# A change to a kernel

A Trainium2 kernel in raw Bass. Each change is traced through the code before it is run; then its result is given, and at the end why.

## The inputs

From the reference program:

~~~python
kernel_name = 'mk_prb_d4_jaxref_r8_e42a52'
~~~

The reference program's inputs, by name, type and shape:

~~~text
L0_attn_x: float32 [4, 512, 256]
L0_attn_A: float32 [256, 64]
L0_attn_B: float32 [256, 64]
L0_attn_C_w: float32 [256, 256]
L0_attn_C_b: float32 [256]
L0_attn_D_w: float32 [256, 256]
L0_attn_D_b: float32 [256]
L0_attn_log_delta: float32 [256]
L0_ffn_in_gamma: float32 [256]
L0_ffn_in_beta: float32 [256]
L0_ffn_agg_w: float32 [256, 256]
L0_ffn_agg_b: float32 [256]
L0_ffn_pn_gamma: float32 [256]
L0_ffn_pn_beta: float32 [256]
L0_ffn_d1_w: float32 [256, 1024]
L0_ffn_d1_b: float32 [1024]
L0_ffn_d2_w: float32 [1024, 256]
L0_ffn_d2_b: float32 [256]
L0_ffn_bc_w: float32 [256, 256]
L0_ffn_bc_b: float32 [256]
L0_ffn_gate_w: float32 [256, 256]
L0_ffn_gate_b: float32 [256]
L0_ffn_out_gamma: float32 [256]
L0_ffn_out_beta: float32 [256]
L1_ffn_gate_w: float32 [32, 256]
L1_ffn_gate_b: float32 [32]
L1_ffn_w_gate: float32 [32, 256, 128]
L1_ffn_b_gate: float32 [32, 128]
L1_ffn_w_up: float32 [32, 256, 128]
L1_ffn_b_up: float32 [32, 128]
L1_ffn_w_down: float32 [32, 128, 256]
L1_ffn_b_down: float32 [32, 256]
L2_attn_Wq: float32 [256, 1024]
L2_attn_Wk: float32 [256, 1024]
L2_attn_Wv: float32 [256, 2048]
L2_attn_Wg: float32 [256, 2048]
L2_attn_Ws: float32 [256, 1024]
L2_attn_Wo: float32 [2048, 256]
L2_attn_g_norm_weight: float32 [128]
L2_ffn_ln1_w: float32 [256]
L2_ffn_ln2_w: float32 [256]
L2_ffn_kv_d_w: float32 [256, 64]
L2_ffn_q_d_w: float32 [256, 64]
L2_ffn_k_u_w: float32 [64, 128]
L2_ffn_v_u_w: float32 [64, 256]
L2_ffn_q_u_w: float32 [64, 128]
L2_ffn_rope_k_w: float32 [256, 128]
L2_ffn_rope_q_w: float32 [64, 128]
L2_ffn_o_w: float32 [256, 256]
L2_ffn_sh_gate: float32 [256, 128]
L2_ffn_sh_up: float32 [256, 128]
L2_ffn_sh_down: float32 [128, 256]
L2_ffn_r_gate: float32 [7, 256, 128]
L2_ffn_r_up: float32 [7, 256, 128]
L2_ffn_r_down: float32 [7, 128, 256]
L2_ffn_router_w: float32 [256, 7]
L2_ffn_router_b: float32 [7]
L3_attn_qkv: float32 [256, 768]
L3_attn_o_proj: float32 [256, 256]
L3_attn_gamma: float32 [256]
L3_attn_beta: float32 [256]
L3_ffn_gate_w: float32 [256, 8]
L3_ffn_w0: float32 [8, 256, 512]
L3_ffn_w1: float32 [8, 256, 512]
L3_ffn_wo: float32 [8, 512, 256]
L3_ffn_decoder_segment_ids: int32 [4, 256]
L3_ffn_decoder_positions: int32 [4, 256]
~~~

## The kernel

This version passes the check below. Parts that the changes do not touch are left out, as marked.

~~~python
from contextlib import ExitStack
import numpy as np
import concourse.bass as bass
from concourse import mybir
F32 = mybir.dt.float32
ALU = mybir.AluOpType
ACT = mybir.ActivationFunctionType
AX = mybir.AxisListType
P = 128
ROW = 260
B, T, D = 4, 512, 256
TOK = B * T
# ... lines 13 to 18 stand in the diff
C_KEYS = C_COUNT + 32
C_SPARE = C_KEYS + 2
# ... lines 21 to 27 left out
class Steps:
    def __init__(self, eng, sem, base=0, total=None):
        self.eng, self.sem, self.base, self.total, self.n = eng, sem, base, total, 0
    def __call__(self, instruction):
        instruction.then_inc(self.sem, 1)
        self.n += 1
        self.eng.wait_ge(self.sem, self.base + self.n)
    def close(self):
        assert self.total is None or self.n == self.total, self.n
# ... lines 37 to 39 left out
class Stage:
    def __init__(self, nc, keep, scope, name):
        self.nc, self.keep, self.scope, self.name = nc, keep, scope, name
    def sem(self, name):
        handle = self.nc.alloc_semaphore(name=f"{self.name}_{name}")
        self.keep.append(handle)
        return handle
    def sb(self, name, shape):
        return self.scope.enter_context(self.nc.sbuf_tensor(f"{self.name}_{name}", shape, F32))
    def sb_parts(self, name, shape):
        r = mybir.dt.float32r
        return Split(*(self.scope.enter_context(self.nc.sbuf_tensor(f"{self.name}_{name}_{x}", shape, r))
                       for x in ("hi", "lo")))
    def ps(self, name, shape):
        return self.scope.enter_context(self.nc.psum_tensor(f"{self.name}_{name}", shape, F32))
class Split:
    def __init__(self, hi, lo):
        self.hi, self.lo = hi, lo
# ... lines 58 to 61 left out
        ins = pe.matmul(out, a, b, start=start and k == 0, stop=stop and k == 2, **kw)
# ... lines 63 to 77 left out
def col_group(t, g, p):
    return t[:].rearrange("d c (g q p) -> d c g q p", q=P, p=2)[:, :, g, :, p]
def setup(nc, st, core, dram, zeros, out_T, also_load):
    sem = st.sem
# ... lines 82 to 115 left out
    do(eng.scalar_tensor_tensor(out=var[:], in0=raw[:, :, 2], scalar=4.0 / D, in1=var[:],
                                op0=ALU.mult, op1=ALU.add))
    do(eng.scalar_tensor_tensor(out=var[:], in0=raw[:, :, 5], scalar=4.0 / D, in1=var[:],
                                op0=ALU.mult, op1=ALU.add))
# ... lines 120 to 124 left out
class Normalise:
    BANKS = 4
    BY_DVE = 0
    def __init__(self, st, core, src, tok_out, out_T, eps, rms=False, gain=None, shift=None, also_load=None, ring=4,
                 turned=None, parts=2, row=None, banks=None):
        self.core, self.src, self.tok_out, self.out_T, self.eps, self.rms = core, src, tok_out, out_T, eps, rms
        self.gain, self.shift, self.also_load, self.ring, self.parts = gain, shift, also_load, ring, parts
        self.PER = TILES // parts
        self.raw = st.sb("raw", [P, TILES, 6])
# ... lines 134 to 139 left out
            self.turned = st.ps("turned", [P, self.BANKS, 512]) if turned is None else turned
            banks = [self.turned[:, k, :] for k in range(self.BANKS)]
        self.banks = banks
# ... lines 143 to 145 left out
        self.rows_ready, self.rows_turned, self.rows_taken = (
            st.sem("rows_ready"), st.sem("rows_turned"), st.sem("rows_taken"))
        self.taken_by_dve = st.sem("taken_by_dve")
        self.n_gain = (gain is not None) + (shift is not None)
        self.do = None
    def row_of(self, t):
        return self.tok_out[:, t, :] if self.tok_out is not None else self.row[t % self.ring]
    def bank(self, t):
        return self.banks[t % len(self.banks)]
    def of(self, part):
        return range(part * self.PER, (part + 1) * self.PER)
    def sync(self, sp):
        for k, w in enumerate((self.gain, self.shift)):
            if w is not None:
                sp.dma_start(self.gs[:, k, :], in_chunks(w), allow_slow_non_contiguous=True).then_inc(self.gain_in, 16)
        if self.also_load is not None:
            self.also_load(sp)
    def part_stats(self, dve, part):
        raw, tiles = self.raw, slice(part * self.PER, (part + 1) * self.PER)
        if self.do is None:
            self.do = Steps(dve, self.dve_step)
        do = self.do
# ... lines 168 to 179 left out
        do(dve.scalar_tensor_tensor(out=x, in0=raw[:, tiles, 2], scalar=4.0 / D, in1=x, op0=ALU.mult, op1=ALU.add))
        do(dve.scalar_tensor_tensor(out=x, in0=raw[:, tiles, 5], scalar=4.0 / D, in1=x, op0=ALU.mult, op1=ALU.add))
# ... lines 182 to 198 left out
    def part_rows(self, dve, part):
        for t in self.of(part):
            self.tile_row(dve, t)
    def vector(self, dve):
        for part in range(self.parts):
            self.part_stats(dve, part)
        for part in range(self.parts):
            self.part_rows(dve, part)
    def part_power(self, pool, part):
        tiles = slice(part * self.PER, (part + 1) * self.PER)
        pool.wait_ge(self.var_ready, part + 1)
        pool.tensor_tensor(self.rstd[:, tiles], self.var[:, tiles], self.core.consts[:, C_HALF:C_HALF + self.PER],
                           ALU.pow).then_inc(self.rstd_ready, 1)
    def gpsimd(self, pool):
        for part in range(self.parts):
            self.part_power(pool, part)
    def tile_turn(self, pe, t):
        pe.wait_ge(self.rows_ready, t + 1)
        before, by_act = t - len(self.banks), TILES - self.BY_DVE
        if before >= by_act:
            pe.wait_ge(self.taken_by_dve, before - by_act + 1)
        elif before >= 0:
            pe.wait_ge(self.rows_taken, before + 1)
        for c in range(DC):
            ins = pe.transpose(self.bank(t)[:, c * P:(c + 1) * P], self.row_of(t)[:, c * P:(c + 1) * P], self.core.ident)
        ins.then_inc(self.rows_turned, 1)
    def tensor(self, pe, behind=None):
        for t in range(TILES):
            self.tile_turn(pe, t)
            if behind is not None and t >= 2:
                pe.wait_ge(self.rows_taken, t - 1)
                behind(t - 2)
        if behind is not None:
            for t in range(TILES - 2, TILES):
                pe.wait_ge(self.rows_taken, t + 1)
                behind(t)
    def tile_out(self, act, t):
        act.wait_ge(self.rows_turned, t + 1)
        out, turned = col_group(self.out_T, t // 2, t % 2), self.bank(t)[:, 0:D]
        if not self.n_gain:
            act.activation(out, turned.rearrange("p (c q) -> p c q", c=DC), ACT.Copy).then_inc(self.rows_taken, 1)
# ... lines 240 to 246 left out
        ins.then_inc(self.rows_taken, 1)
# ... lines 248 to 256 left out
    def last_tiles_out(self, dve):
        dve.wait_ge(self.gain_in, 16 * self.n_gain)
        for t in range(TILES - self.BY_DVE, TILES):
            dve.wait_ge(self.rows_turned, t + 1)
            out = col_group(self.out_T, t // 2, t % 2)
            for c in range(DC):
                ins = dve.tensor_scalar(out[:, c, :], self.bank(t)[:, c * P:(c + 1) * P], self.gs[:, 0, c:c + 1],
# ... lines 264 to 302 stand in the diff
        block.vector(n.vector)
        block.gpsimd(n.gpsimd)
        block.tensor(n.tensor)
        block.scalar(n.scalar)
class MixWeights:
    HIDDEN = 1024
    def __init__(self, st, dram):
        self.dram, HC = dram, self.HIDDEN // P
        self.c, self.d, self.g, self.agg, self.bc = (st.sb(n, [P, DC, D]) for n in ("w_c", "w_d", "w_g", "w_agg", "w_bc"))
        self.up, self.down = st.sb("w1", [P, DC, self.HIDDEN]), st.sb("w2", [P, HC, D])
        self.cols, self.b1, self.rows = st.sb("cols", [P, 5, DC]), st.sb("b1", [B, self.HIDDEN]), st.sb("rows", [B, 6, D])
        self.ab, self.out_norm = st.sb("ab", [P, 2, DC, 64]), st.sb("out_norm", [P, 2, D])
        self.proj_in, self.small_in, self.agg_in, self.mlp_in, self.out_in = (st.sem(n) for n in (
            "proj_w_in", "small_in", "agg_w_in", "mlp_w_in", "out_norm_in"))
        self.SMALL = 16 * 14
    def load(self, sp):
        dram = self.dram
# ... lines 320 to 324 left out
        for k, n in enumerate(("in_gamma", "in_beta", "agg_b", "pn_gamma", "pn_beta", "d2_b")):
            sp.dma_start(self.rows[:, k, :], on_all_partitions(dram["L0_ffn_" + n], B)).then_inc(self.small_in, 16)
# ... lines 327 to 335 left out
def layer0_mix(nc, st, core, w, gsT, gateT, last_rows, also_store):
    sem = st.sem
    HC = w.HIDDEN // P
    KS = 4
    cols, rows, ab = w.cols, w.rows, w.ab
# ... lines 341 to 344 left out
    raw, mean, var, rstd = st.sb("traw", [B, 6]), st.sb("tmean", [B, 1]), st.sb("tvar", [B, 1]), st.sb("trstd", [B, 1])
# ... lines 346 to 348 left out
    turned, hidden_turned, to_all, out_rows = pS[:, 0:DC * B], pS[:, 8:8 + HC * B], pS[:, 48:48 + DC * B], pS[0:B, 256:512]
# ... lines 350 to 557 left out
    sem = st.sem
# ... lines 559 to 562 left out
    raw = st.sb("raw", [P, TILES, 6])
# ... lines 564 to 642 left out
class Attention1:
    HD, H2, PAD = 16, 8, 32
    def __init__(self, st, core, slots, bank4):
        HD, H2, PAD = self.HD, self.H2, self.PAD
        self.core, self.slots = core, slots
        self.keys, self.e = st.sb("keys", [P, 2, DC, P]), st.sb("e", [P, 2, H2, P])
        self.vals, self.sums = st.sb("vals", [P, 2, H2, PAD]), st.sb("sums", [P, 2, DC, P])
        self.inv, self.part = st.sb("inv", [P, 2, H2]), st.sb("part", [P, 2, H2, HD])
        self.ps = bank4[:].rearrange("q j (p c k) -> q j p c k", p=2, c=DC)
        self.po = st.ps("out", [P, 2, 2, DC, P])
        (self.ones, self.keys_ready, self.vals_ready, self.scores_ready, self.exp_ready, self.masked, self.summed,
         self.sums_copied, self.out_ready, self.inv_ready, self.scaled, self.tile_done) = (st.sem(n) for n in (
             "ones keys_ready vals_ready scores_ready exp_ready masked summed sums_copied out_ready inv_ready scaled "
             "tile_done").split())
    def own(self, t, p):
        return t.rearrange("q (h two d) -> q h two d", two=2, d=self.HD)[:, :, p, :]
    def sync(self, sp):
        self.slots.load_rest(sp)
    def gpsimd(self, pool):
        pool.memset(self.vals[:], 1.0).then_inc(self.ones, 1)
    SENT = 8
# ... lines 664 to 668 left out
        def scores(g, p, first=False):
# ... lines 670 to 693 left out
        scores(0, 0, first=True)
# ... lines 695 to 707 left out
        core, HD = self.core, self.HD
# ... lines 709 to 744 left out
        core, HD, H2 = self.core, self.HD, self.H2
# ... lines 746 to 772 left out
class AbcWeights:
    WQ, WV = 3 * DC * P, 3 * DC * P + 2 * DC * 2 * P
    WC = WV + 2 * D
    def __init__(self, st, dram, raw):
        self.dram, self.PV = dram, 2 * P
        self.raw, self.parts = raw, st.sb_parts("w", [P, 2, self.WC])
        self.arrived, self.hi_ready, self.split = [st.sem("w0_in"), st.sem("w1_in")], st.sem("w_hi"), st.sem("w_split")
# ... lines 780 to 785 left out
    def load(self, sp, slot, hp):
        for k, n in enumerate(("Ws", "Wq", "Wk")):
            sp.dma_start(self.qks(self.raw, slot)[:, k, :, :],
                         in_chunks(self.dram["L2_attn_" + n])[:, :, bass.ds(hp * P, P)]
                         ).then_inc(self.arrived[slot], 16)
        for k, n in enumerate(("Wv", "Wg")):
            sp.dma_start(self.vg(self.raw, slot)[:, k, :, :],
                         in_chunks(self.dram["L2_attn_" + n])[:, :, bass.ds(hp * self.PV, self.PV)]
                         ).then_inc(self.arrived[slot], 16)
        sp.dma_start(self.out(self.raw, slot), in_chunks(self.dram["L2_attn_Wo"])[:, bass.ds(hp * 2, 2), :]
                     ).then_inc(self.arrived[slot], 16)
# ... lines 797 to 803 stand in the diff
    PER = 2 * B
    ROUNDS = HP // 2
    ones = core.consts[:, C_ONE:C_ONE + 1].to_broadcast([P, T])
    w_raw, w_in_parts, w_out, w_qks, w_vg, load = w.raw, w.parts, w.out, w.qks, w.vg, w.load
# ... lines 808 to 811 left out
    v, gate = (st.sb(n, [P, 2, NCH, PV]) for n in ("v", "gate"))
    sm, am = st.sb("sm", [P, 2, NCH, P]), st.sb("am", [P, 2, NCH, P])
# ... lines 814 to 819 left out
    on = st.sb("on", [P, 2, NCH, DV])
# ... lines 821 to 825 left out
    pc = st.ps("pc", [P, T])
# ... lines 827 to 839 left out
    BEFORE = {"s": ("gate_ready", 2, 0, 0), "k": ("k_tok_ready", 1, 0, 0), "q": ("hv_step", 3, 0, 0),
              "v0": ("s_clipped", 1, 1, 1), "v1": ("k_copied", 1, 1, 1), "g0": ("q_copied", 1, 1, 1),
              "g1": ("v_copied", 2, 1, 1), "kt": ("v_copied", 2, 2, 1), "et": ("gate_ready", 2, 1, 1)}
    per_unit = {"v_copied": 2, "gate_ready": 2, "hv_step": 3, "v_ready": 2, "g_ready": 2, "tanh_ready": 2, "r_ready": 2}
    def bank(name):
# ... lines 845 to 850 stand in the diff
    heads8 = lambda a: a.rearrange("t c (h m) -> t (c h) m", h=2)
    def gated_by(k):
        return gate[:, k % 2].rearrange("t c (h v) -> t c h v", h=2)
    def split_in(u, k):
        return {1: (1, (u - k) * (96 // PER) + 96), 5: (0, (u - k) * (96 // PER) + 192)}.get(k)
    def last_round(u):
        return isinstance(u, int) and u >= PER * (ROUNDS - 1)
    def rounds(eng, unit):
        for u in range(ROUNDS * PER):
            unit(u, u % PER, u == 0, u == ROUNDS * PER - 1)
    with nc.Block() as block:
        @block.sync
# ... lines 863 to 868 stand in the diff
                    load(sp, slot, i * 2 + slot)
            rn.sync(sp)
            sp.wait_ge(w_split, HP * B)
            w2.load(sp)
        @block.gpsimd
        def _(pool):
            def rest_of_weights(slot, n):
                pool.wait_ge(w_hi, n)
                pool.tensor_tensor(w_in_parts.lo[:, slot, :], w_raw[:, slot, :],
                                   w_in_parts.hi[:, slot, :].bitcast(F32), ALU.subtract).then_inc(w_split, B)
            def unit(u, k, first, last):
# ... lines 880 to 888 left out
                pool.wait_ge(s["rstd_ready"], u + 1)
                pool.wait_ge(s["gate_ready"], 2 * (u + 1))
# ... lines 891 to 896 stand in the diff
        def _(pe):
            def ring_free(name, u):
                by, per, step, own = BEFORE[name]
                if own or u:
                    pe.wait_ge(s[by], per * u + step)
# ... lines 902 to 912 left out
            def project_tokens(name, half, u, k):
# ... lines 914 to 916 left out
                for t in range(2):
                    at = b * T + (2 * half + t) * P
# ... lines 919 to 930 left out
            def scores(u, k):
# ... lines 932 to 935 left out
                for c in range(NCH):
                    for h in range(2):
                        rows, cols = slice(DK * h, DK * h + DK), slice(c * P, (c + 1) * P)
                        ins = pe.matmul(pst[:, h, c, :], kT[rows, k % 2, cols], qT[rows, k % 2, cols],
                                        start=True, stop=True)
                ins.then_inc(s["scores_ready"], 1)
# ... lines 942 to 947 stand in the diff
                    for h in range(2):
                        m = slice(DK * h, DK * h + DK)
                        ins = pe.matmul(pc[m, c * DK:(c + 1) * DK], k_tok[:, k % 2, c, m], e_tok[:, k % 2, c, m],
# ... lines 951 to 1000 left out
            def weights(u, k):
# ... lines 1002 to 1004 left out
                for c in range(NCH):
                    for h in range(2):
                        rows, cols = slice(DK * h, DK * h + DK), slice(c * P, (c + 1) * P)
# ... lines 1008 to 1010 left out
                for c in range(1, NCH):
                    for h in range(2):
                        rows = slice(DK * h, DK * h + DK)
# ... lines 1014 to 1022 left out
            def part(steps, u, k):
# ... lines 1024 to 1032 left out
            def unit(u, k, first, last):
# ... lines 1034 to 1046 left out
                if not first:
                    emit(u - 1, (k - 1) % PER)
                project("g0")
# ... lines 1050 to 1056 stand in the diff
            pe.wait_ge(s["gate_ready"], 2 * HP * B)
            for t in rn.of(0):
                rn.tile_turn(pe, t)
            turn_out(HP * B - 1)
            emit(HP * B - 1, PER - 1)
# ... lines 1062 to 1064 left out
        def _(act):
            act.preload_act_table(ACT.Exp)
            act.wait_ge(s["once_in"], 16)
            def split_weights(slot, loads):
                act.wait_ge(w_in[slot], loads)
                act.activation(w_in_parts.hi[:, slot, :], w_raw[:, slot, :], ACT.Copy).then_inc(w_hi, B)
            def copy(ready, n, out, in_, done, **kw):
                act.wait_ge(s[ready], n)
                act.activation(out, in_, ACT.Copy, **kw).then_inc(s[done], 1)
# ... lines 1074 to 1089 left out
            def emit(u):
                act.wait_ge(s["o_turned"], u + 1)
                act.activation(oT.hi[:], pde[:], ACT.Copy, scale=gnorm[:, 0:1]).then_inc(s["oT_ready"], 1)
            def unit(u, k, first, last):
                n, kn = u + 1, (k + 1) % PER
                if not last:
                    project_e(n, kn)
# ... lines 1097 to 1102 stand in the diff
                act.activation(ex[:], lg[:], ACT.Exp).then_inc(s["ex_ready"], 1)
                if not last:
                    project_v(n, kn, 1)
# ... lines 1106 to 1112 stand in the diff
                        i = h * NCH + c
                        act.activation(sq[:, h, c, :], pov[:, h, c, :], ACT.Square, accum_out=ms[:, i:i + 1]
# ... lines 1115 to 1132 left out
        def _(dve):
# ... lines 1134 to 1138 left out
            def project_k(u, k):
                dve.wait_ge(s["k_ready"], u + 1)
                dve.tensor_copy(kT[:, k % 2], bank("k")[:]).then_inc(s["k_copied"], 1)
# ... lines 1142 to 1188 left out
            def split_out(u):
                dve.wait_ge(s["oT_ready"], u + 1)
                dve.scalar_tensor_tensor(out=oT.lo[:], in0=pde[:], scalar=gnorm[:, 0:1], in1=oT.hi[:].bitcast(F32),
                                         op0=ALU.mult, op1=ALU.subtract).then_inc(s["oT_split"], 1)
            def emit(u, k):
                dve.wait_ge(s["y_ready"], u + 1)
                b = k % B
                x = core.x[:, 4 * b:4 * b + 4, :]
# ... lines 1197 to 1202 stand in the diff
                if not last:
                    project_s(n, kn)
                if not first:
                    gated(u - 1)
                if not last:
# ... lines 1208 to 1213 left out
                dve.tensor_tensor(lgT[:], pc[:], rT[:, k % 2], ALU.mult).then_inc(s["lgT_ready"], 1)
# ... lines 1215 to 1225 left out
                do = Steps(dve, s["den_step"], 2 * u, 2)
                do(dve.reduce_sum(den[:], heads8(ex[:]), AX.X))
                do(dve.reciprocal(den[:], den[:]))
                do.close()
                dve.tensor_tensor(heads8(wt[:]), heads8(ex[:]), den[:].unsqueeze(2).to_broadcast([P, 8, DK]),
# ... lines 1231 to 1252 stand in the diff
            rn.part_stats(dve, 1)
            gated(HP * B - 1)
            split_out(HP * B - 1)
            rn.part_rows(dve, 1)
            emit(HP * B - 1, PER - 1)
class Attention2Weights:
    def __init__(self, st, dram, row):
        LAT = 64
        at = 0
# ... lines 1262 to 1277 left out
    def load(self, sp):
        for dst, src in self.loads:
            sp.dma_start(dst, src).then_inc(self.loaded, 16)
def layer2_attention(nc, st, core, dram, aT, w, also_load):
    sem = st.sem
    H, LAT, HD = 16, 64, 16
    G = 4 * B
    VW = HD + 1
# ... lines 1286 to 1322 left out
        for pair in range(2):
# ... lines 1324 to 1637 left out
    s.gate, s.up, s.down = dram["L1_ffn_w_gate"], dram["L1_ffn_w_up"], dram["L1_ffn_w_down"]
# ... lines 1639 to 1646 left out
    s.gate, s.up, s.down, s.down_b = dram["L2_gate"], dram["L2_up"], dram["L2_down"], None
# ... lines 1648 to 1653 left out
    s.gate, s.up, s.down, s.down_b = dram["L3_ffn_w0"], dram["L3_ffn_w1"], dram["L3_ffn_wo"], None
# ... lines 1655 to 1658 left out
    def __init__(self, st, spec):
        self.spec = spec
        self.w, self.bias = st.sb("router_w", [P, DC, 32]), st.sb("router_b", [P, spec.routed])
        self.loaded, self.padded = st.sem("router_in"), st.sem("router_padded")
    def load(self, sp):
        sp.dma_start(self.w[:, :, 0:self.spec.routed], in_chunks(self.spec.router)).then_inc(self.loaded, 16)
        sp.dma_start(self.bias[:], on_all_partitions(self.spec.router_bias, P)).then_inc(self.loaded, 16)
    def gpsimd(self, pool):
        pool.memset(self.w[:, :, self.spec.routed:32], 0.0).then_inc(self.padded, 1)
def experts(nc, st, core, spec, aT, router, also_load):
    sem = st.sem
    E = spec.experts
    I = spec.gate.shape[2]
    MC = I // P
    U = 4 if MC == 1 else 2
    ROUNDS = E // U
    BLOCKS = TB
    assert TOK == BLOCKS * 512 and ROUNDS > 1 and E % U == 0
    PER = BLOCKS * MC
    STEPS = U * PER
    LAG = 3 if spec.kind == "swiglu" else 2
# ... lines 1680 to 1682 left out
    PIECES = WC // PIECE
# ... lines 1684 to 1688 left out
    raw, hidden = st.sb("raw", [P, 2, 512]), st.sb_parts("hidden", [P, RING, 512])
# ... lines 1690 to 1692 left out
        gate, up = st.sb("gate", [P, 2, 512]), st.sb("up", [P, 2, 512])
# ... lines 1694 to 1701 left out
    def load(sp, u, e):
        for view, src, pattern in ((gate_w, spec.gate, "e (c p) i -> p (e c) i"),
                                   (up_w, spec.up, "e (c p) i -> p (e c) i"),
                                   (down_w, spec.down, "e (m p) d -> p (e m) d")):
            sp.dma_start(view(w_raw, u), src[bass.ds(e, 1)].rearrange(pattern, p=P)).then_inc(w_in[u], 16)
# ... lines 1707 to 1719 left out
        for half in range(2):
# ... lines 1721 to 1728 left out
    py = st.ps("py", [P, 2, 4, D])
    g_ready, u_ready, g_taken, u_taken = (sem(n) for n in ("g_ready", "u_ready", "g_taken", "u_taken"))
    silu_ready, up_clipped = sem("silu_ready"), sem("up_clipped")
    raw_ready, hi_ready, hidden_ready = sem("raw_ready"), sem("hi_ready"), sem("hidden_ready")
    y_ready, y_taken = sem("y_ready"), sem("y_taken")
    R, K = spec.routed, spec.top
# ... lines 1735 to 1737 left out
    weight, hit, total = st.sb("weight", [P, TILES, K]), st.sb("hit", [P, TILES, R]), st.sb("total", [P, TILES])
    a_hi, lo_by_dve, lo_by_pool, step, picked, sigmoid_done = (sem(n) for n in (
        "a_hi", "lo_by_dve", "lo_by_pool", "step", "picked", "sigmoid_done"))
    turned_ready, turned_copied, products = sem("turned_ready"), sem("turned_copied"), sem("products")
    HALF = TILES // 2
    turned, turned_sb = ([t[:, h, 0:2 * P] for h in range(2)] for t in (pu, raw))
# ... lines 1744 to 1752 left out
        do = Steps(dve, step)
# ... lines 1754 to 1786 left out
        first = LAG if U == 2 else 0
        step = 3 if PIECES > 1 else 1
# ... lines 1789 to 1797 left out
    with nc.Block() as block:
# ... lines 1799 to 1928 left out
        def _(dve):
# ... lines 1930 to 1958 left out
            def rest_of_hidden(i, k):
                dve.wait_ge(y_ready, i * STEPS + k + 1)
                dve.wait_ge(hi_ready, i * STEPS + k + 1)
                dve.tensor_tensor(hidden.lo[:, k % RING, :], raw[:, k % 2, :], hidden.hi[:, k % RING, :].bitcast(F32),
                                  ALU.subtract).then_inc(hidden_ready, 1)
# ... lines 1964 to 1973 left out
            def body(i, first, last):
                for k in range(STEPS + (LAG + 1 if last else 0)):
# ... lines 1976 to 1979 left out
                    if not (first and k <= behind) and k - 1 - behind < STEPS:
                        rest_of_hidden(i, k - 1 - behind)
                    done = k - LAG - 1
                    if done % MC == MC - 1 and not (first and done < 0):
                        weigh(i, done // MC)
# ... lines 1985 to 1991 stand in the diff
        rows = self.blocks * P
        self.xs = nc.dram_tensor(layer + "_slots_in", [rows, ROW], F32).ap()
        self.ys = nc.dram_tensor(layer + "_pairs_out", [PAIR_ROWS + self.K * TOK, D], F32).ap()
        self.cleared, self.scattered, self.loaded = st.sem("cleared"), st.sem("scattered"), st.sem("loaded")
        self.router_in, self.ROUTER = st.sem("router_in"), 16 * (1 + (spec.router_bias is not None))
    def clear(self, sp, zeros):
        for rows, zero in self.clearings(zeros):
# ... lines 1999 to 2005 stand in the diff
        self.owner = st.sb("owner", [P, self.blocks])
        self.to_row = st.scope.enter_context(st.nc.sbuf_tensor(st.name + "_to_row", [P, self.blocks], u32))
        self.router = st.sb("router_w", [P, DC, self.E])
        self.router_b = st.sb("router_b", [P, self.E]) if self.spec.router_bias is not None else None
# ... lines 2010 to 2013 left out
    def scatter(self, pool, core, first, end):
        for n in range(first, end):
            k, t = n // TILES, n % TILES
            pool.indirect_dma_start(self.xs[:, :], bass.IndirectOffsetOnAxis(ap=self.row_of[:, k, t:t + 1], axis=0),
                                    core.rows[:, t, :], None).then_inc(self.scattered, 16)
# ... lines 2019 to 2026 left out
        do(dve.scalar_tensor_tensor(out=spare[:], in0=marks[:, :, 0], scalar=0.0,
                                    in1=core.consts[:, C_SLOT + blocks.start:C_SLOT + blocks.stop],
                                    op0=ALU.is_equal, op1=ALU.mult))
        do(dve.tensor_tensor(self.to_row[:, blocks], turn[:], spare[:], ALU.add))
    def pair_rows(self, t):
        return self.ys[PAIR_ROWS:PAIR_ROWS + self.K * TOK, :].rearrange("(k t q) d -> t q k d", k=self.K, t=TILES)[t]
class Slots1(Slots):
# ... lines 2034 to 2039 left out
    def place(self, st):
        E, I = self.E, self.I
# ... lines 2042 to 2053 left out
    def load_first(self, sp):
# ... lines 2055 to 2060 left out
        spec = self.spec
# ... lines 2062 to 2077 left out
        self.gate, self.up = (st.sb(n, [P, self.E, DC * self.I]) for n in ("gate_w", "up_w"))
        self.down = st.sb("down_w", [P, self.E, self.MC * D])
        self.LOADED = 16 * (2 * DC + self.MC)
    def load(self, sp):
        self.load_router(sp)
        for to, src, chunks in ((self.gate, self.spec.gate, DC), (self.up, self.spec.up, DC),
                                (self.down, self.spec.down, self.MC)):
            for c in range(chunks):
                sp.dma_start(to[:].rearrange("p e (c n) -> p e c n", c=chunks)[:, :, c, :],
                             src[:, c * P:(c + 1) * P, :].rearrange("e p n -> p e n")).then_inc(self.loaded, 16)
def slots_route(nc, st, core, r, aT, norm, beside=None, weights=None, send=None, then=None):
    sem = st.sem
    spec, E, K, NB = r.spec, r.E, r.K, r.blocks
# ... lines 2091 to 2108 left out
    at = scratch("at", E * TILES).rearrange(by_expert, e=E)
# ... lines 2110 to 2124 left out
        turned, turned_sb = sofar_bank[:, 0:2 * P], scratch("turned", 2 * P)
# ... lines 2126 to 2130 left out
    with nc.Block() as block:
# ... lines 2132 to 2226 left out
        def _(dve):
            norm.vector(dve)
            do = Steps(dve, s["step"])
# ... lines 2230 to 2278 left out
            for k in range(K):
                do(dve.tensor_tensor(mine, hit[:, k], by_tiles, ALU.mult))
                do(dve.reduce_sum(slot[:, k, :], mine, AX.X))
                dve.tensor_copy(r.row_of[:, k, :], slot[:, k, :]).then_inc(s["slots_ready"], 1)
# ... lines 2283 to 2296 left out
            dve.wait_ge(s["act_done"], 1 + (r.cw is not None))
# ... lines 2298 to 2300 left out
            if r.cw is not None:
                both = member
                do(dve.tensor_tensor(both, hit[:, 0], hit[:, 1], ALU.add))
                for k in range(2, K):
                    do(dve.tensor_tensor(both, both, hit[:, k], ALU.add))
                do(dve.tensor_tensor(member, member, total[:].unsqueeze(2).to_broadcast([P, TILES, E]), ALU.mult))
                do(dve.tensor_tensor(r.cw[:], r.cw[:], member, ALU.mult))
# ... lines 2308 to 2315 stand in the diff
                if k:
                    dve.wait_ge(added, 2 * r.K * g + 2 * (k - 1) + t % 2 + 1)
                dve.scalar_tensor_tensor(out=core.x[:, t, :], in0=landed[:, t, k, :], scalar=r.weight[:, t, k:k + 1],
                                         in1=core.x[:, t, :], op0=ALU.mult, op1=ALU.add).then_inc(added, 1)
def slots_experts(nc, st, core, r):
    sem = st.sem
    spec, E, K, I, NB = r.spec, r.E, r.K, r.I, r.blocks
# ... lines 2323 to 2340 left out
    landed = r.gate_up[:].rearrange("p (t e) c k i -> p t (e c k i)", t=TILES)[:, :, 0:K * D].rearrange(
        "p t (k d) -> p t k d", k=K)
    px, pgu = st.ps("px", [P, 2, 512]), st.ps("pgu", [P, 2, 512])
    ph, py = st.ps("ph", [P, 2, 512]), st.ps("py", [P, 2, 512])
# ... lines 2345 to 2349 left out
    back_in = [sem(f"back_in{g}") for g in range(GROUPS)]
    with nc.Block() as block:
        @block.sync
        def _(sp):
            sp.wait_ge(r.scattered, 16 * r.PAIRS)
            for c in range(CHUNKS):
# ... lines 2356 to 2359 left out
                for k in range(n):
                    some = CH // n
                    sp.dma_start(xb[:, c % XR, k * some:(k + 1) * some],
                                 r.xs[(c * CH + k * some) * P:(c * CH + (k + 1) * some) * P, :].rearrange(
# ... lines 2364 to 2370 stand in the diff
            pe.wait_ge(r.loaded, r.LOADED)
            def turn_x(i):
# ... lines 2373 to 2414 left out
            for half in range(2):
                for i in range(2):
                    for j in range(STRIPS):
                        rows, q = slice(E * j, E * j + E), 2 * half + i
# ... lines 2419 to 2486 left out
        def _(dve):
# ... lines 2488 to 2526 left out
            for i in range(NP + 1):
# ... lines 2528 to 2530 left out
                    hide(i - 1)
                if i < NP:
# ... lines 2533 to 2539 stand in the diff
    RING = 4
    xb = st.sb("xb", [P, RING, 1, ROW])
# ... lines 2542 to 2545 left out
    landed = r.gate[:].rearrange("p (t e) (k d) -> p t (e k) d", t=TILES // 2, d=D).rearrange(
        "p g (t k) d -> p (g t) k d", t=2)
    pg, pu = st.ps("pg", [P, 2, 512]), st.ps("pu", [P, 2, 512])
    px, ph, py = st.ps("px", [P, 512]), st.ps("ph", [P, 512]), st.ps("py", [P, 2, 512])
# ... lines 2550 to 2552 left out
    back_in, out_stored = [sem(f"back_in{g}") for g in range(GROUPS)], sem("out_stored")
    with nc.Block() as block:
        @block.sync
        def _(sp):
# ... lines 2557 to 2564 left out
            for t in range(TILES):
                sp.dma_start(landed[:, t], r.pair_rows(t)).then_inc(back_in[t // 2], 16)
            for g in range(GROUPS):
                sp.wait_ge(s["added"], 2 * K * (g + 1))
# ... lines 2569 to 2579 left out
        def _(pe):
# ... lines 2581 to 2590 left out
            def gate(b, e):
# ... lines 2592 to 2687 left out
    def __init__(self, st, dram):
        self.dram = dram
        self.qkvT, self.o = st.sb("qkvT", [P, 3 * DC, D]), st.sb("o_w", [P, DC, D])
        self.qk, self.vo = self.qkvT[:, 0:DC], self.o[:]
        self.loaded, self.ready, self.copied = st.sem("loaded"), st.sem("w_ready"), st.sem("w_copied")
    def load(self, sp):
        sp.dma_start(self.qkvT[:], in_chunks(self.dram["L3_qkvT"])).then_inc(self.loaded, 16)
        sp.dma_start(self.o[:], in_chunks(self.dram["L3_attn_o_proj"])).then_inc(self.loaded, 16)
    def tensor(self, pe, banks):
        pe.wait_ge(self.loaded, 32)
        for bank, left, right in ((banks[0], self.qkvT[:, 0:DC], self.qkvT[:, DC:2 * DC]),
                                  (banks[1], self.qkvT[:, 2 * DC:3 * DC], self.o)):
            for c in range(DC):
                for k in range(DC):
                    ins = pe.matmul(bank[:, c * D:(c + 1) * D], left[:, k, c * P:(c + 1) * P], right[:, k, :],
                                    start=(k == 0), stop=(k == DC - 1))
            ins.then_inc(self.ready, 1)
# ... lines 2705 to 2710 left out
def layer3_attention(nc, st, core, weights, aT, slots, sent):
# ... lines 2712 to 2725 left out
    with nc.Block() as block:
# ... lines 2727 to 2828 left out
        def _(dve):
# ... lines 2830 to 2852 left out
            for b in range(B):
                if b + 1 < B:
                    copy_v(b + 1)
                dve.wait_ge(s["turned"], 3 * b + 2)
# ... lines 2857 to 2859 left out
                dve.wait_ge(s["turned"], 3 * b + 3)
# ... lines 2861 to 2870 left out
def build(nc, dram, out):
    with ExitStack() as keep:
        core, used, lasting = Core(), [], []
        def resident(name, shape):
            return keep.enter_context(nc.sbuf_tensor(name, shape, F32))
# ... lines 2876 to 2881 stand in the diff
        core.neg = core.consts[:, C_NEG:C_NEG + P]
        core.blk = core.consts[:, C_BLK:C_BLK + P]
        def run(name, f, *args, **kw):
            with ExitStack() as scope:
                f(nc, Stage(nc, used, scope, name), core, *args, **kw)
        def channel_major(scope, layer):
            return scope.enter_context(nc.sbuf_tensor(f"{layer}_xnT", [P, DC, TOK], F32))
        if 0 in LAYERS:
            with ExitStack() as scope:
# ... lines 2891 to 2896 stand in the diff
                run("s", setup, dram, zeros, core.xnT, w0.load)
                gsT, gateT, last_rows = st.sb("gsT", [P, DC, TOK]), st.sb("gateT", [P, DC, TOK]), st.sb("last", [B, D])
                run("m0", layer0_mix, w0, gsT, gateT, last_rows, lambda sp: (r1.clear(sp, zeros), r3.clear(sp, zeros)))
                run("j0", layer0_join, w0, gsT, gateT)
        if 1 in LAYERS:
            with ExitStack() as scope:
                r1.place(Stage(nc, used, scope, "f1"))
                with ExitStack() as inner:
                    core.xnT = channel_major(inner, "l1")
                    norm1 = Normalise(Stage(nc, used, inner, "n1"), core, core.x, core.xn, core.xnT, 1e-5,
                                      also_load=r1.load_first)
# ... lines 2908 to 2910 left out
        if 2 in LAYERS:
            release(nc, used)
            with ExitStack() as scope:
                st = Stage(nc, used, scope, "l2")
                aT = st.sb("aT", [P, DC, TOK])
                router2 = Router2(st, layer2_spec(dram))
                with ExitStack() as inner:
                    raw = Stage(nc, used, inner, "a2").sb("w_raw", [P, 2, AbcWeights.WC])
                    w2 = Attention2Weights(Stage(nc, used, inner, "b2"), dram, raw[:].rearrange("p s n -> p (s n)"))
# ... lines 2920 to 2927 stand in the diff
                release(nc, used)
                r3.place(Stage(nc, used, scope, "f3"))
                with ExitStack() as inner:
                    with ExitStack() as routing:
                        xnT = channel_major(routing, "l3")
                        norm3 = Normalise(Stage(nc, used, routing, "n3"), core, core.x, core.xn, xnT, 1e-5,
                                          also_load=r3.load)
# ... lines 2935 to 2938 left out
                        SENT = TILES // 4
# ... lines 2940 to 2999 left out
def kernel(**inputs):
# ... lines 3001 to 3004 left out
    dram = {n: nc.dram_tensor(n + "_dram", a.shape, mybir.dt.from_np(a.dtype), kind="ExternalInput").ap()
# ... lines 3006 to 3010 left out
~~~

## The check

Each version is built for the chip and then run in the instruction-level simulator with its race detector on. The run must end, and the outputs must be finite and agree with the reference within bounds. A version can fail by a data race, a semaphore race, a deadlock, NaN or inf, wrong values, a read of memory that it has not written, or a refusal by the build. The simulator fills memory that was never written with NaN and refuses most reads of bytes that still belong to an earlier tile.

## Change 1, to the kernel above

~~~diff
--- before.py
+++ after.py
@@ -13,6 +13,7 @@
 TILES = TOK // P
 DC = D // P
 GROUPS = TILES // 2
+SOON = TILES // 2
 TB = T // P
 NEG = -1e30
 C_ID, C_TRI, C_NEG, C_BLK, C_EVEN, C_HALF, C_ONE, C_COUNT = 0, 128, 256, 384, 512, 514, 530, 531
@@ -264,39 +265,75 @@
                                         self.gs[:, 1, c:c + 1], ALU.mult, ALU.add)
             ins.then_inc(self.taken_by_dve, 1)
 class NormaliseSplit(Normalise):
-    BEHIND, AT = 3, 8
-    def __init__(self, st, core, src, tok_out, dst, eps, w):
-        Normalise.__init__(self, st, core, src, tok_out, None, eps, also_load=w.load_first)
-        self.dst, self.w, self.hi_out = dst, w, st.sem("hi_out")
+    BEHIND = 3
+    def __init__(self, st, core, src, tok_out, dst, eps, w, late):
+        Normalise.__init__(self, st, core, src, tok_out, None, eps, parts=B, banks=[None] * self.BANKS)
+        self.dst, self.w, self.late, self.hi_out = dst, w, late, st.sem("hi_out")
+    def sync(self, sp):
+        self.w.load(sp, 0, 0)
+        self.late.load(sp, 0)
+        self.w.load(sp, 1, 1)
+    def gpsimd(self, pool):
+        for part in range(SOON // self.PER):
+            self.part_power(pool, part)
+    def tensor(self, pe):
+        for t in range(SOON):
+            self.tile_turn(pe, t)
+    def tile_rest(self, dve, t):
+        lo, hi = (col_group(x, t // 2, t % 2) for x in (self.dst.lo, self.dst.hi))
+        dve.tensor_tensor(lo, self.bank(t)[:, 0:D].rearrange("p (c q) -> p c q", c=DC), hi.bitcast(F32),
+                          ALU.subtract).then_inc(self.rows_taken, 1)
+    def tile_hi(self, act, t):
+        act.wait_ge(self.rows_turned, t + 1)
+        act.activation(col_group(self.dst.hi, t // 2, t % 2),
+                       self.bank(t)[:, 0:D].rearrange("p (c q) -> p c q", c=DC), ACT.Copy).then_inc(self.hi_out, 1)
     def vector(self, dve):
-        for part in range(self.parts):
+        for part in range(SOON // self.PER):
             self.part_stats(dve, part)
-        for t in range(TILES + self.BEHIND):
-            if t < TILES:
+        for t in range(SOON + self.BEHIND):
+            if t < SOON:
                 self.tile_row(dve, t)
             if t >= self.BEHIND:
-                n = t - self.BEHIND
-                dve.wait_ge(self.hi_out, n + 1)
-                lo, hi = (col_group(x, n // 2, n % 2) for x in (self.dst.lo, self.dst.hi))
-                dve.tensor_tensor(lo, self.bank(n)[:, 0:D].rearrange("p (c q) -> p c q", c=DC), hi.bitcast(F32),
-                                  ALU.subtract).then_inc(self.rows_taken, 1)
+                dve.wait_ge(self.hi_out, t - self.BEHIND + 1)
+                self.tile_rest(dve, t - self.BEHIND)
         w = self.w
         dve.wait_ge(w.hi_ready, B)
         dve.tensor_tensor(w.parts.lo[:, 0, :], w.raw[:, 0, :], w.parts.hi[:, 0, :].bitcast(F32), ALU.subtract
                           ).then_inc(w.split, B)
     def scalar(self, act):
         w = self.w
-        for t in range(TILES):
-            if t == self.AT:
-                act.wait_ge(w.arrived[0], 96)
-                act.activation(w.parts.hi[:, 0, :], w.raw[:, 0, :], ACT.Copy).then_inc(w.hi_ready, B)
-            act.wait_ge(self.rows_turned, t + 1)
-            act.activation(col_group(self.dst.hi, t // 2, t % 2),
-                           self.bank(t)[:, 0:D].rearrange("p (c q) -> p c q", c=DC), ACT.Copy).then_inc(self.hi_out, 1)
+        for t in range(SOON):
+            self.tile_hi(act, t)
+        act.wait_ge(w.arrived[0], 96)
+        act.activation(w.parts.hi[:, 0, :], w.raw[:, 0, :], ACT.Copy).then_inc(w.hi_ready, B)
+    def use_bank(self, bank):
+        self.banks = [bank[:, k * D:(k + 1) * D] for k in range(2)]
+    def late_pair(self, batch, half):
+        first = batch * self.PER + 2 * half
+        return range(first, first + 2)
+    def late_turn(self, pe, batch, half):
+        for t in self.late_pair(batch, half):
+            pe.wait_ge(self.rows_ready, t + 1)
+            pe.wait_ge(self.rows_taken, t - t % 2)
+            for c in range(DC):
+                ins = pe.transpose(self.bank(t)[:, c * P:(c + 1) * P], self.row_of(t)[:, c * P:(c + 1) * P],
+                                   self.core.ident)
+            ins.then_inc(self.rows_turned, 1)
+    def late_hi(self, act, batch, half):
+        act.wait_ge(self.rows_turned, self.late_pair(batch, half).stop)
+        for t in self.late_pair(batch, half):
+            self.tile_hi(act, t)
+    def late_rest(self, dve, batch, half):
+        pair = self.late_pair(batch, half)
+        dve.wait_ge(self.hi_out, pair.stop)
+        for t in pair:
+            self.tile_rest(dve, t)
 def normalise(nc, st, core, *args, **kw):
     in_stage(nc, Normalise(st, core, *args, **kw))
-def normalise_split(nc, st, core, *args):
-    in_stage(nc, NormaliseSplit(st, core, *args))
+def normalise_split(nc, st, core, n):
+    turned = st.ps("turned", [P, n.BANKS, 512])
+    n.banks = [turned[:, k, :] for k in range(n.BANKS)]
+    in_stage(nc, n)
 def in_stage(nc, n):
     with nc.Block() as block:
         block.sync(n.sync)
@@ -797,7 +834,7 @@
     def load_first(self, sp):
         for slot in range(2):
             self.load(sp, slot, slot)
-def layer2_abc(nc, st, core, dram, a, w, aT, w2):
+def layer2_abc(nc, st, core, dram, a, w, aT, w2, norm):
     sem = st.sem
     HP, DK, DV, NCH = 8, 64, 128, TB
     PV = 2 * DV
@@ -845,6 +882,12 @@
         return ring[BANK[name]]
     def chunks(a):
         return a.rearrange("t (c m) -> t c m", c=NCH)
+    norm.use_bank(pc[:])
+    late = norm.late
+    late.places += [x.rearrange("p a n -> p (a n)").rearrange("p (k d) -> p k d", d=D) for x in (
+        v[:, 1], gate[:, 1], am[:].rearrange("p h c q -> p h (c q)"), on[:].rearrange("p h c v -> p h (c v)"))]
+    def late_batch(u):
+        return u + 2 if u + 2 < B else None
     pst = pab[:].rearrange("j h (c t) -> j h c t", c=NCH)
     pov = pde[:].rearrange("t h (c v) -> t h c v", c=NCH)
     pyy = pab[:].rearrange("t b (c v) -> t (b c) v", v=PV)
@@ -863,6 +906,7 @@
         def _(sp):
             sp.dma_start(gnorm[:], dram["L2_attn_g_norm_weight"].unsqueeze(1),
                          allow_slow_non_contiguous=True).then_inc(s["once_in"], 16)
+            late.load(sp, 1)
             for i in range(1, ROUNDS):
                 for slot in range(2):
                     sp.wait_ge(s["y_ready"], (i - 1) * PER + (slot + 1) * B)
@@ -891,6 +935,10 @@
                 pool.tensor_tensor(gated_by(k), gated_by(k),
                                    rstd[:].rearrange("t (h c) -> t c h", h=2).unsqueeze(3).to_broadcast(
                                        [P, NCH, 2, DV]), ALU.mult).then_inc(s["gr_ready"], 1)
+            late.add_second(pool, 0)
+            norm.part_power(pool, 2)
+            late.add_second(pool, 1)
+            norm.part_power(pool, 3)
             rounds(pool, unit)
             rn.part_power(pool, 1)
         @block.tensor
@@ -942,6 +990,8 @@
             def chunk_sums(u, k):
                 pe.wait_ge(s["k_tok_ready"], u + 1)
                 pe.wait_ge(s["e_tok_ready"], u + 1)
+                if u and late_batch(u - 1) is not None:
+                    pe.wait_ge(norm.rows_taken, (late_batch(u - 1) + 1) * norm.PER)
                 if not (isinstance(u, int) and u == 0):
                     pe.wait_ge(s["wT_ready"], u)
                 for c in range(3):
@@ -1050,7 +1100,12 @@
                 turn_w(u)
                 project("g1")
                 weights(u, k)
+                batch = late_batch(u)
+                if batch is not None:
+                    norm.late_turn(pe, batch, 0)
                 project("kt et")
+                if batch is not None:
+                    norm.late_turn(pe, batch, 1)
                 ov(u, k)
             part("s q k v0 v1 g0 g1 kt et", 0, 0)
             rounds(pe, unit)
@@ -1097,6 +1152,8 @@
                     project_q(n, kn)
                 if not first:
                     emit(u - 1)
+                if first:
+                    act.wait_ge(late.summed, 2)
                 if not last:
                     project_v(n, kn, 0)
                 act.wait_ge(s["logit_step"], 2 * (u + 1))
@@ -1106,7 +1163,13 @@
                     project_g(n, kn, 0)
                 if not last:
                     project_g(n, kn, 1)
+                batch = late_batch(u)
+                if batch is not None:
+                    norm.late_hi(act, batch, 0)
+                if not last:
                     project_turned(n, kn, ("kt", "et"))
+                if batch is not None:
+                    norm.late_hi(act, batch, 1)
                 act.wait_ge(s["ov_ready"], u + 1)
                 for h in range(2):
                     for c in range(NCH):
@@ -1197,6 +1260,7 @@
                 dve.tensor_tensor(x, pyy, x, ALU.add).then_inc(s["y_added"], 1)
             def unit(u, k, first, last):
                 n, kn = u + 1, (k + 1) % PER
+                batch = late_batch(u)
                 mask("scores_ready", sm, "sm_ready", u)
                 prefix_v(u)
                 prefix_k(u)
@@ -1231,22 +1295,33 @@
                                   ALU.mult).then_inc(s["wt_ready"], 1)
                 if not first:
                     emit(u - 1, (k - 1) % PER)
+                if batch is not None:
+                    norm.part_rows(dve, batch)
                 dve.wait_ge(s["w_turned"], u + 1)
                 dve.tensor_tensor(wT[:], pc[:], rT[:, k % 2], ALU.mult).then_inc(s["wT_ready"], 1)
                 if not last:
                     project_g(n, kn, 0)
                     project_r(n, kn, 1)
+                if first:
+                    dve.wait_ge(late.summed, late.LOT)
                 mask("am_sums", am, "am_ready", u)
+                if batch is not None:
+                    norm.late_rest(dve, batch, 0)
+                    norm.late_rest(dve, batch, 1)
                 if not last:
                     project_g(n, kn, 1)
                 if last:
                     rn.part_rows(dve, 0)
                 mean_square(u)
+                if first:
+                    norm.part_stats(dve, 3)
             project_s(0, 0)
             project_k(0, 0)
             project_c(0, 0)
             project_r(0, 0, 0)
             project_r(0, 0, 1)
+            late.add_first(dve)
+            norm.part_stats(dve, 2)
             project_g(0, 0, 0)
             project_g(0, 0, 1)
             rounds(dve, unit)
@@ -1985,7 +2060,7 @@
             rounds(dve, body)
 class Slots:
     def __init__(self, nc, st, layer, spec):
-        self.spec = spec
+        self.spec, self.kept_weight = spec, None
         self.E, self.K, self.I = spec.routed, spec.top, spec.gate.shape[2]
         self.blocks = self.K * TILES + self.E - self.FEWER
         self.PAIRS = self.K * TILES
@@ -1999,7 +2074,7 @@
             sp.dma_start(rows, zero).then_inc(self.cleared, 16)
     def place_pairs(self, st):
         u32 = mybir.dt.uint32
-        self.weight = st.sb("weight", [P, TILES, self.K])
+        self.weight = self.kept_weight if self.kept_weight is not None else st.sb("weight", [P, TILES, self.K])
         self.cw = st.sb("cw", [P, TILES, self.E]) if self.spec.down_b is not None else None
         self.row_of = st.scope.enter_context(st.nc.sbuf_tensor(st.name + "_row_of", [P, self.K, TILES], u32))
         self.owner_of = st.scope.enter_context(st.nc.sbuf_tensor(st.name + "_owner_of", [P, self.blocks], u32))
@@ -2308,8 +2383,8 @@
             if then is not None:
                 dve.sem_inc(s["scratch_free"], 1)
                 then.vector(dve)
-def add_pairs(dve, core, r, landed, back_in, added):
-    for g in range(GROUPS):
+def add_pairs(dve, core, r, landed, back_in, added, groups=GROUPS):
+    for g in range(groups):
         dve.wait_ge(back_in[g], 32)
         for k in range(r.K):
             for t in (2 * g, 2 * g + 1):
@@ -2364,7 +2439,7 @@
                                      "(b q) d -> q b d", q=P)).then_inc(first_in[k] if c == 0 else x_in[c % XR], 16)
             for k in range(YR):
                 sp.wait_ge(stored[k], 32 * (NP // YR))
-            for t in range(TILES):
+            for t in range(SOON):
                 sp.dma_start(landed[:, t], r.pair_rows(t)).then_inc(back_in[t // 2], 16)
         @block.tensor
         def _(pe):
@@ -2533,7 +2608,42 @@
                     clip(i)
                     if 2 * i % CH == 0:
                         find_rows(2 * i // CH)
-            add_pairs(dve, core, r, landed, back_in, s["added"])
+            add_pairs(dve, core, r, landed, back_in, s["added"], SOON // 2)
+class LatePairs:
+    LOT = TB
+    def __init__(self, st, core, r, room):
+        self.core, self.r = core, r
+        room = room.rearrange("p c n -> p (c n)").rearrange("p (t k d) -> p t k d", t=self.LOT, k=r.K)
+        self.places = [room[:, t] for t in range(self.LOT)]
+        self.arrived, self.added = [st.sem(f"late_in{n}") for n in range(2)], st.sem("late_added")
+        self.step, self.summed = st.sem("late_step"), st.sem("late_summed")
+    def load(self, sp, n):
+        for t in range(self.LOT):
+            at = n * self.LOT + t
+            sp.dma_start(self.places[at], self.r.pair_rows(SOON + at)).then_inc(self.arrived[n], 16)
+    def add_first(self, dve):
+        dve.wait_ge(self.arrived[0], 16 * self.LOT)
+        for k in range(self.r.K):
+            for t in range(self.LOT):
+                x = self.core.x[:, SOON + t, :]
+                if k:
+                    dve.wait_ge(self.added, (k - 1) * self.LOT + t + 1)
+                dve.scalar_tensor_tensor(out=x, in0=self.places[t][:, k, :], scalar=self.r.weight[:, SOON + t, k:k + 1],
+                                         in1=x, op0=ALU.mult, op1=ALU.add).then_inc(self.added, 1)
+        dve.wait_ge(self.added, self.r.K * self.LOT)
+    def add_second(self, pool, half):
+        if half == 0:
+            pool.wait_ge(self.arrived[1], 16 * self.LOT)
+        do = Steps(pool, self.step, 6 * half, 6)
+        for t in (2 * half, 2 * half + 1):
+            rows, at = self.places[self.LOT + t], SOON + self.LOT + t
+            x = self.core.x[:, at, :]
+            do(pool.tensor_tensor(rows, rows, self.r.weight[:, at, :].unsqueeze(2).to_broadcast([P, self.r.K, D]),
+                                  ALU.mult))
+            do(pool.tensor_tensor(rows[:, 0:2, :], rows[:, 0:2, :], rows[:, 2:4, :], ALU.add))
+            do(pool.tensor_tensor(rows[:, 0, :], rows[:, 0, :], rows[:, 1, :], ALU.add))
+            pool.tensor_tensor(x, x, rows[:, 0, :], ALU.add).then_inc(self.summed, 1)
+        do.close()
 def slots_experts3(nc, st, core, r, out):
     sem = st.sem
     E, K, I, MC, NB = r.E, r.K, r.I, r.MC, r.blocks
@@ -2876,6 +2986,7 @@
         core.x, core.rows = resident("x", [P, TILES, D]), resident("xn", [P, TILES, ROW])
         core.xn, core.marks = core.rows[:, :, 0:D], core.rows[:, :, D:ROW]
         core.consts = resident("consts", [P, C_END])
+        pair_weight = resident("pair_weight", [P, TILES, 4])
         core.ab_sum, core.bcT = resident("ab_sum", [P, DC]), resident("bcT", [P, DC, B])
         core.ident = core.consts[:, C_ID:C_ID + P]
         core.tri = core.consts[:, C_TRI:C_TRI + P]
@@ -2891,6 +3002,7 @@
                 st = Stage(nc, used, scope, "l0")
                 zeros = st.sb("zeros", [P, 2 * ROW])
                 r1 = Slots1(nc, st, "l1", layer1_spec(dram))
+                r1.kept_weight = pair_weight[:]
                 r3 = Slots3(nc, Stage(nc, lasting, scope, "f3"), "l3", layer3_spec(dram))
                 w0 = MixWeights(Stage(nc, used, scope, "m0"), dram)
                 core.xnT = channel_major(scope, "l0")
@@ -2920,8 +3032,10 @@
                     with ExitStack() as linear:
                         a = Stage(nc, used, linear, "l2").sb_parts("xnT", [P, DC, TOK])
                         w = AbcWeights(Stage(nc, used, linear, "a2"), dram, raw)
-                        run("n2", normalise_split, core.x, core.xn, a, 1e-5, w)
-                        run("a2", layer2_abc, dram, a, w, aT, w2)
+                        late = LatePairs(Stage(nc, used, linear, "n2"), core, r1, aT[:])
+                        n2 = NormaliseSplit(Stage(nc, used, linear, "n2"), core, core.x, core.xn, a, 1e-5, w, late)
+                        run("n2", normalise_split, n2)
+                        run("a2", layer2_abc, dram, a, w, aT, w2, n2)
                     run("b2", layer2_attention, dram, aT, w2, router2.load)
                 w3 = Attention3Weights(Stage(nc, lasting, scope, "w3"), dram)
                 run("f2", experts, layer2_spec(dram), aT, router2, w3.load)
~~~

### Trace

1. Hunks in order.
 - `SOON = 8`.
 - `NormaliseSplit`: four parts of four tiles; tiles 0-7 run in stage n2, tiles 8-15 through `late_turn`, `late_hi`, `late_rest`. Semaphores rows_ready, rows_turned, hi_out, rows_taken, var_ready, rstd_ready.
 - `layer2_abc`: takes `norm`; PSUM `pc` becomes two 256-column late banks; late landing places in `v[:,1]`, `gate[:,1]`, `am`, `on`; added work on SP, Pool, PE, Act and DVE.
 - `Slots.kept_weight`; `add_pairs(groups)`; `slots_experts` fetches and adds only tiles 0-7.
 - `LatePairs`: five semaphores, adds for tiles 8-15.
 - `build`: resident `pair_weight` [P,16,4], and new construction in layer 2.

2. Stage n2. PER = 16/4 = 4, so SOON covers parts 0 and 1. DVE runs rows 0..3, then rest(0) at t=3, since BEHIND is 3. PE tile 4 has before = 0 and waits rows_taken 1, which rest(0) gives; tile 7 waits 4. Rest(n) waits hi_out n+1. At the end rows_ready, rows_turned, hi_out and rows_taken are all 8. The slot 0 weights come by 3+2+1 = 6 DMAs, 96, and `act.wait_ge(w.arrived[0], 96)` matches. Slot 1 is still loaded, for the existing k=1 split with bias 96. No deadlock here.

3. Weights and the first half of the pairs. `r1.weight` used to live in the f1 scope, which closes before layer 2. `r1.kept_weight = pair_weight[:]` is set before `r1.place`, so the routing writes the resident bytes under `self.weight`. In `slots_experts` the DMAs of tiles 0-7 give back_in[0..3] 32 each, and four groups wait for exactly those. The waits on `stored` remain ahead of these reads, so `ys` is complete before later blocks read it. The new DMAs do not use the released r1 semaphores.

4. First late lot. Room is `aT`, 2*2048 = 4096 floats, and 4 tiles * 4 * 256 = 4096. The load is in n2; `dve.wait_ge(self.arrived[0], 64)` is the full count of four DMAs. For k=1, t=0 the wait is added ≥ 1; for k=3, t=3 it is 12; the last is 16. Each x tile is therefore final before its next term, and before `part_stats(dve, 2)`. Could the final `aT` writes clobber these rows? `rn.part_rows` begins only in the last unit; printed `rn.tile_turn` follows it, so the output comes far later.

5. Second late lot. Each place is 1024 floats: 4*256 for v and gate halves, 2*4*128 for am and on. Pool waits arrived[1] = 64. Per tile three stepped operations run, so two tiles give 6 = total; the second half starts at base 6. All operands are SBUF, legal for Pool. The Trainium skill's GPSIMD page warns that consecutive Pool instructions do not order the cores; the steps here wait on each completion anyway.

6. Are those places overwritten too early? Tile 0 uses `v[:,1]`, tile 1 `gate[:,1]`. Act waits summed 2 before `project_v(1, 1, 0)`, and its gate work follows that wait. DVE's `project_g(1, 1, 0)` comes before its own wait for summed 4. Its body is left out; the gate chain carries tanh_ready from Act, whose `project_g` is behind the summed wait. `am` is written by `mask("am_sums", ...)` after `dve.wait_ge(late.summed, late.LOT)`. `on` has a writer left out; the printed gated work for unit 0 runs in unit 1, after that same wait. No printed line violates the order.

7. Pool against DVE: can they block each other? Pool does add_second(0) (summed 2), then part_power(2) needing var_ready 3, given by DVE before its rounds. Then add_second(1) gives summed 4, freeing DVE in unit 0. part_power(3) waits var_ready 4, from `norm.part_stats(dve, 3)` after `mean_square(0)`. Pool's unit 0 begins only afterwards. The consumer of its gr_ready is `gated(0)`, in unit 1; DVE needs rstd_ready 4 only in unit 1's `part_rows(dve, 3)`. Statistics 3 read x tiles 12-15 after summed 4. The circle does not close on the printed lines.

8. Unit 0 over PE, Act, DVE. DVE writes rows 8-11 before waiting w_turned; PE turned w without needing them. PE `weights` uses wT; its entry waits are left out, but it must consume what DVE made out of `pc`. Then late_turn(2,0): rows_ready 9 and 10, rows_taken 8, already met. Both tiles go into `pc`, columns 0-255 and 256-511. Act waits rows_turned 10, so PE has finished with the bank; DVE waits hi_out 10, so Act has finished too. PE's next pair waits rows_taken 10. This matters because the Trainium skill's PSUM page says even disjoint columns of one bank × quadrant collide between engines; the pairwise waits keep them apart.

9. Is there a cycle between the two pairs? PE must project kt and et of unit 1 between them. By `BEFORE`, kt waits v_copied 4 and et waits gate_ready 3. Act issues v halves earlier, and DVE issues `project_g(1,1,0)` before late_rest. DVE does not need `project_g(1,1,1)` before the second pair. Act takes hi 8 and 9, kt and et, then hi 10 and 11; PE's pair 10,11 waits rows_taken 10 from DVE's first rest. Then rows_taken reaches 12, DVE goes to project_g half 1, and PE reaches `ov`. The am mask waits on sums left out in part; `weights` precedes late_turn, so the printed order permits it.

10. Reuse of `pc` and first read of late columns. chunk_sums(1) waits rows_taken (2+1)*4 = 12, chunk_sums(2) waits 16; for u=3 `late_batch(2)` is None. Batch 2 is tiles 8-11, column groups 4 and 5, columns 1024-1535, as `b * T` expects. Projections of unit 2 occur in unit 1. Could "s" of unit 2 read before late_rest? Its ring wait is gate_ready 2*2+0 = 4, which needs DVE's `project_g(1, 1, 1)`, placed after both late_rest calls; VectorE is FIFO by the skill's TensorE page. That closes the "s" read; the analogous unit 3 needs gate_ready 6, after batch 3's rests.

11. Interaction with residual adds. emit(2) adds into x tiles 8-11 in unit 3 and emit(3) into 12-15 in unit 4; rows of those tiles were written in units 0 and 1. Pool's adds to tiles 12-15 finish before unit 0's am mask. No overlap.

12. Builder matters. `banks=[None]*4` avoids a long-lived PSUM tensor, and the n2 stage allocates `turned` for its own block only. `self.do` is kept across two blocks, so its engine handle is reused; whether handles differ per block is not printed. SBUF growth is 256 bytes resident plus the small statistics that now outlive n2; the total cannot be formed. Five semaphores are added, and their total cannot be formed either.

13. Weighing. No printed line yields a certain fault. The riskiest access is the late transpose into the shared `pc` bank, closed by `pe.wait_ge(self.rows_taken, t - t % 2)` and the added wait in chunk_sums. Remaining risk lies in left-out bodies and resource totals. Forecast: it passes.

Verdict before the run: it passes the check (chance of passing: 75 in 100).

### Result

The version passed the check. It also gave the right result on a Trainium2 chip.

## Why change 1 passed

A near version failed with a data race:

~~~text
PsumBankConflict: PSUM bank conflict (core 0): Activation READ(a2_pc) and the earlier PE WRITE(a2_pc) both use PSUM bank 5, partitions 0-31, and nothing orders them: the earlier instruction is PE instruction #1410 and engine Activation is only synchronized with PE instructions through #1408.
Prior Instruction I-9560 :  PE Matmult out=[dt.float32@a2_pc_set+384:[[512, 128], [1, 128]]] in=[dt.float32@consts_set:[[794, 128], [1, 128]], dt.float32@xn_set+2468:[[4160, 128], [1, 128]]] start_tensor_calc=True stop_tensor_calc=True is_transpose=True tile_size=(128, 128) tile_position=(0, 0)  update:S[n2_rows_turned]++1
[cut]
~~~

From that version to this one:

~~~diff
--- before.py
+++ after.py
@@ -321,4 +321,5 @@
             ins.then_inc(self.rows_turned, 1)
     def late_hi(self, act, batch, half):
+        act.wait_ge(self.rows_turned, self.late_pair(batch, half).stop)
         for t in self.late_pair(batch, half):
             self.tile_hi(act, t)
~~~

The place most easily broken is the shared bank `pc`. `use_bank` puts both late tiles of a pair into it, as columns 0-255 and 256-511, so PE writes the second tile into the bank from which Act reads the first. The line that keeps them apart is `act.wait_ge(self.rows_turned, self.late_pair(batch, half).stop)` in `late_hi`: for batch 2, half 0 it asks for 10, so both tiles' transposes have completed before Act's first read.

The near version lacks exactly this line. There `tile_hi` waits only `t + 1`, which is 9 for tile 8, while PE may still be transposing tile 9. The message shows an Activation read of `a2_pc` against PE's transpose at `a2_pc_set+384`, the second chunk of the bank's second tile, in PSUM bank 5; Activation was synchronized only through PE #1408 while the write is #1410. The columns differ, but the conflict is counted by bank and partitions. That rule is in the message and in the Trainium skill's PSUM page.

In the other directions, `dve.wait_ge(self.hi_out, pair.stop)` holds DVE until Act has read both tiles, `pe.wait_ge(self.rows_taken, t - t % 2)` holds the next pair, and the added wait in `chunk_sums` holds the next unit's sums.

The trace in hindsight. The forecast was right, and step 8 decided it: "Act waits rows_turned 10, so PE has finished with the bank". The near version's message confirms that this wait is needed.

Step 13 is incomplete: the two waits that it says close the `pc` bank are also in the near version, and the wait in `late_hi`, which step 8 names, belongs with them. Recounted: pair stop 10, `rows_taken` 8 and 10 before the two pairs of batch 2, then 12 and 16 in `chunk_sums`; `LatePairs` room 4096 floats; Pool's steps 6 and 12; DVE's `added` 16.

Steps 6, 7, 8 and 9 leaned in part on left-out bodies: `project_g`, a writer of `on`, the waits of `weights` and the am sums. Step 12 left the SBUF total, the semaphore count and the engine handle kept in `self.do` open. The result settles these doubts for this version under the check; the chip run gave the right result.

To carry over. When a change packs two tiles that different engines write and read into one PSUM bank, check that each engine waits for the whole pair to be finished, or that waits otherwise order every two engines' accesses to the bank, since disjoint columns of one bank and quadrant still conflict.
